# A change to a kernel

A Trainium2 kernel in raw Bass. Each change is traced through the code before it is run; then its result is given, and at the end why.

## The inputs

From the reference program:

~~~python
kernel_name = 'mk_gnn_preln_d2_gnn_r8_d529f2'
~~~

The reference program's inputs, by name, type and shape:

~~~text
x: float32 [6250, 512]
src: int32 [100000]
dst: int32 [100000]
L0_gnn_W: float32 [8, 512, 64]
L0_gnn_att_w: float32 [8, 128]
L1_gnn_norm1_g: float32 [512]
L1_gnn_norm1_b: float32 [512]
L1_gnn_norm2_g: float32 [512]
L1_gnn_norm2_b: float32 [512]
L1_gnn_W_conv: float32 [512, 512]
L1_gnn_b_conv: float32 [512]
L1_gnn_Wq: float32 [512, 512]
L1_gnn_Wk: float32 [512, 512]
L1_gnn_Wv: float32 [512, 512]
L1_gnn_Wo: float32 [512, 512]
L1_gnn_proj: float32 [256, 64]
~~~

## The kernel

This version passes the check below. Parts that the changes do not touch are left out, as marked.

~~~python
from contextlib import ExitStack
import concourse.bass as bass
from concourse import mybir
P = 128
F32 = mybir.dt.float32
BF16 = mybir.dt.bfloat16
I32 = mybir.dt.int32
I16 = mybir.dt.int16
ALU = mybir.AluOpType
ACT = mybir.ActivationFunctionType
AX_X = mybir.AxisListType.X
N = 6250
E = 100000
D = 512
KD = D // P
H, O = 8, 64
TILES = (N + P - 1) // P
LAST = N - (TILES - 1) * P
ACC_W = D + H
# ... lines 20 to 23 left out
BIG = 1e30
COLS = 1024
ROW_BITS = 10
# ... lines 27 to 34 left out
assert EDGE_ROWS * EDGE_COLS == E and 2 * PAD_COLS >= LOT - 1 and 2 * TILES <= P and P * COLS == 1 << ALL_BITS
SB = COLS // P
LOTS = SB // 2
ROWS = -(-(E + TILES * (LOT - 1)) // COLS)
GROUP = 16
GROUPS = -(-ROWS // GROUP)
ROWS_G = GROUPS * GROUP
OFF = 128.0
SHADOW = 2
assert ROWS % SHADOW == 0
# ... lines 45 to 50 left out
class Steps:
    def __init__(self, sem, names):
        self.sem, self.names, self.n = sem, list(names), 0
        self.at = {name: i + 1 for i, name in enumerate(self.names)}
        assert len(self.at) == len(self.names)
    def done(self, instruction, name):
        assert self.names[self.n] == name, (self.names[self.n], name)
# ... lines 58 to 61 left out
def build(nc, x, src, dst, W0, att_w, norm1_g, norm1_b, norm2_g, norm2_b, W_conv, b_conv, Wq, Wk, Wv, Wo, proj, out):
    with ExitStack() as ctx:
# ... lines 64 to 69 left out
        v, s, g, pet = nc.vector, nc.scalar, nc.gpsimd, nc.tensor
# ... lines 71 to 77 left out
        acc = sb("acc", [P, TILES, ACC_W], F32)
        gathered_ad = sb("gathered_ad", [P, SB, ROWS_G, H], F32)
        keys = sb("keys", [P, 2, COLS], F32)
        wk = sb("wk", [P, 2, COLS], F32)
        minorA = sb("minorA", [P, SB, P], I16)
        minorB = sb("minorB", [P, SB, P], I16)
        nodeA = sb("nodeA", [P, SB, P], BF16)
        nodeB = sb("nodeB", [P, SB, P], BF16)
        lastA = sb("lastA", [P, SB, P], BF16)
        tables = sb("tables", [P, 2, LOTS, P], I32)
        tileA = tables[0:1, 0, :, :]
        tileB = tables[0:1, 1, :, :]
        rows = sb("rows", [P, SB, D], F32)
        rows2 = sb("rows2", [P, SB // 2, D], F32)
        onehot = sb("onehot", [P, 2, SB, P], F32)
# ... lines 93 to 106 left out
        alphas = sb("alphas", [P, TILES, 2 * H], F32)
        maxd = sb("maxd", [P, TILES, H], F32)
        Wa = sb("Wa", [P, KD, 2 * H], F32)
        stat = sb("stat", [P, 4, TILES], F32)
        idx = sb("idx", [P, 2, SB], I32)
        zbuf = sb("zbuf", [P, 6, SB, H], F32)
        staged_ad = sb("staged_ad", [P, SB, H], F32)
        wts = sb("wts", [P, 2, SB, H], F32)
        small = sb("small", [P, 96], F32)
        keyX, keyY = keys[:, 0, :], keys[:, 1, :]
        wk1, wk2 = wk[:, 0, :], wk[:, 1, :]
        acc_flat = acc[:, :, :].rearrange("p t w -> p (t w)")
# ... lines 119 to 122 left out
        rows_flat = rows[:, :, :].rearrange("p a b -> p (a b)")
        oh_flat = onehot[:, :, :, :].rearrange("p a b c -> p (a b c)")
        W4 = rows_flat[:, 0:KD * D].rearrange("p (k h o) -> p k h o", k=KD, h=H)
        Wprod = rows_flat[:, KD * D:2 * KD * D].rearrange("p (k h o) -> p k h o", k=KD, h=H)
        attb = oh_flat[:, 0:H * 2 * O].rearrange("p (h a o) -> p h a o", h=H, a=2)
        hbuf = ad_flat[:, 0:2 * D].rearrange("p (a d) -> p a d", a=2)
        hTbuf = ad_flat[:, 2 * D:4 * D].rearrange("p (a d) -> p a d", a=2)
        fbuf = ad_flat[:, 4 * D:6 * D].rearrange("p (a d) -> p a d", a=2)
        junk = ad_flat[:, 6 * D:8 * D].rearrange("p (a d) -> p a d", a=2)
        mask = rows_flat[:, 0:COLS]
        runmax = rows_flat[:, COLS:2 * COLS]
        runmaxE = rows_flat[:, 2 * COLS:2 * COLS + SB * GROUP * (H + 1)].rearrange("p (b r h) -> p b r h", b=SB, r=GROUP)
# ... lines 135 to 138 left out
        def row_bufs(*places):
            pairs = [place[:, 2 * D * n:2 * D * (n + 1)] for place, count in places for n in range(count)]
            assert len(pairs) == 2 * LOTS
            return pairs
        rows_p2 = row_bufs((rows_flat, 4), (keys_flat, 2), (rows2_flat, 2))
# ... lines 144 to 148 left out
        psD = pb("psD", [P, 512], F32)
        psE = pb("psE", [P, 512], F32)
        consts = sem("consts")
        keys_loaded = sem("keys_loaded")
        keys_loaded2 = sem("keys_loaded2")
        w0_loaded = sem("w0_loaded")
        x_loaded = sem("x_loaded")
# ... lines 156 to 166 left out
        hT_ps = sem("hT_ps")
        hT_ready = sem("hT_ready")
        feat_ps = sem("feat_ps")
# ... lines 170 to 181 left out
        ad_kept = sem("ad_kept")
        adT = sem("adT")
        scanned = sem("scanned")
        scanT = sem("scanT")
        last_ready = sem("last_ready")
        slotmax = sem("slotmax")
        taken = sem("taken")
        look_ready = sem("look_ready")
# ... lines 190 to 196 stand in the diff
            at ^= sum(range(1, ROW_BITS + 1)) & 1
            for m in range(ROW_BITS + 1, ALL_BITS + 1):
                n, at = n + 1, at ^ 1
                for js in (m - ROW_BITS, ROW_BITS):
                    plan.append((n, at))
                    n, at = n + 1 + 2 * js, at ^ (js & 1)
            return plan, n, at
# ... lines 204 to 211 stand in the diff
        onehotT_ready = sem("onehotT_ready")
        look_ps = sem("look_ps")
        zstep = sem("zstep")
        w_ready = sem("w_ready")
        idx2 = sem("idx2")
        rows_arrived = [[sem(f"rows_arrived{q}{u}") for u in range(2)] for q in range(2)]
        onehot_ready = sem("onehot_ready")
        weighted = sem("weighted")
        lot_ps = sem("lot_ps")
        lot_added = sem("lot_added")
        LOT_CREDIT, ADD_CREDIT = 2 * LOTS, 2
# ... lines 223 to 239 left out
        zeros8 = small[:, 8:16]
        def tail_sync(sp):
# ... lines 242 to 244 left out
            with sp.Fori(0, ROWS // 2) as i:
                for q in range(2):
                    sp.wait_ge(spread_ps, i * 2 + (q + 1))
                    sp.dma_start(bcast_row[:, q, :], slot_nodes[bass.ds(i * 2 + (q + 2), 1), :]).then_inc(row_loaded[q], 16)
            for q in range(2):
                sp.wait_ge(row_loaded[q], 16 * (1 + ROWS // 2))
            sp.wait_ge(lot_added, ADD_CREDIT + ROWS * LOTS)
# ... lines 252 to 255 left out
            def store_x1(i, q):
                sp.wait_ge(x1_ready, i * 2 + (q + 1))
                sp.dma_start(x1_table[bass.ds(i * (2 * P) + q * P, P), :],
                             acc[:, bass.ds(i * 2 + q, 1), 0:D].rearrange("p a d -> p (a d)")).then_inc(x1_stored, 16)
            with sp.Fori(0, DENSE_PAIRS - 1) as i:
                for q in range(2):
                    store_x1(i, q)
                    sp.dma_start(xin[:, q, :], x[bass.ds(i * (2 * P) + (2 + q) * P, P), :]).then_inc(x_in[q], 16)
            for q in range(2):
                store_x1(DENSE_PAIRS - 1, q)
            sp.wait_ge(x1_ready, TILES)
            sp.dma_start(x1_table[(TILES - 1) * P:TILES * P, :], acc[:, TILES - 1, 0:D]).then_inc(x1_stored, 16)
            with sp.Fori(0, DENSE_PAIRS) as i:
                for q in range(2):
                    sp.wait_ge(h1_ready, i * 4 + (2 * q + 1))
                    sp.dma_start(h1_table[bass.ds(i * (2 * P) + q * P, P), :], hout[:, q, 0, :]).then_inc(h1_stored[q], 16)
# ... lines 272 to 274 left out
        def gather_rows(pool, table, bufs, idx_sem, lot_sem, arrived):
            with pool.Fori(0, ROWS // 2) as i:
                for q in range(2):
                    pool.wait_ge(idx_sem, i * 2 + (q + 1))
                    for hf in range(2):
                        pool.wait_ge(lot_sem, i * 8 + (4 * q + 2 * hf + 2 + LOT_CREDIT - 2 * LOTS))
# ... lines 281 to 290 left out
        def tail_scalar(act, link, links):
            def put_indices(minor_t, r, q, signal):
                s.copy(idx[:, q, :], minor_t[:, :, bass.ds(r, 1)].rearrange("p b a -> p (b a)")).then_inc(signal, 1)
# ... lines 294 to 298 left out
            def nodes(q):
                s.copy(nodes_all[:, q, :], psC[:, :]).then_inc(nodes_ready, 1)
            def weights(q):
                s.activation(wts[:, q, :, :], zbuf[:, 3 * q + 2, :, :], ACT.Exp).then_inc(w_ready, 1)
# ... lines 303 to 311 left out
            with act.Fori(0, ROWS // 2) as i:
# ... lines 313 to 321 left out
            s.activation(stat[:, 2, :], var1, ACT.Sqrt, bias=small[:, 0:1]).then_inc(var1_ready, 1)
            act.wait_ge(rstd1_ready, 1)
            def make_h1(t, q):
                s.activation(hout[:, q, 0, :], acc[:, bass.ds(t, 1), 0:D].rearrange("p a d -> p (a d)"), ACT.Relu,
                             scale=stat[:, 3, bass.ds(t, 1)], bias=stat[:, 1, bass.ds(t, 1)]).then_inc(h1_ready, 1)
# ... lines 327 to 330 left out
            with act.Fori(1, DENSE_PAIRS) as i:
# ... lines 332 to 337 left out
            act.wait_ge(h1_stored[0], 16 * DENSE_PAIRS)
            make_h1(TILES - 1, 0)
            tail2_scalar(act, link, links, put_indices, next_indices)
        def tail_vector(dve, link, links):
# ... lines 342 to 344 left out
            def make_onehot(node_t, r, q, signal):
                v.tensor_tensor(onehot[:, q, :, :], iota_row[:, :].unsqueeze(1).broadcast_to([P, SB, P]),
                                node_t[:, :, bass.ds(r, 1)].broadcast_to([P, SB, P]), ALU.is_equal).then_inc(signal, 1)
            def zops(k, r, q, zbase):
                ps = (psD, psE)[q][:, 0:SB * 2 * H].rearrange("p (b c) -> p b c", c=2 * H)
                z = [zbuf[:, 3 * q + n, :, :] for n in range(3)]
                if k > 0:
                    dve.wait_ge(zstep, zbase + k)
                if k == 0:
                    v.tensor_tensor(z[0], ps[:, :, 0:H],
                                    gathered_ad[:, :, bass.ds(r, 1), :].rearrange("p b a h -> p b (a h)"),
                                    ALU.add).then_inc(zstep, 1)
                elif k == 1:
                    v.scalar_tensor_tensor(z[1], z[0], SLOPE, z[0], ALU.mult, ALU.max).then_inc(zstep, 1)
                elif k == 2:
                    v.tensor_tensor(z[0], z[1], ps[:, :, H:2 * H], ALU.subtract).then_inc(zstep, 1)
                else:
                    v.tensor_scalar(z[2], z[0], 0.0, None, ALU.min).then_inc(zstep, 1)
            def weigh(a, q):
                pair = rows_p2[4 * q + a].rearrange("p (x o) -> p x o", o=O)
                v.tensor_tensor(pair, pair, wts[:, q, 2 * a:2 * a + 2, :].rearrange("p b h -> p (b h)").unsqueeze(2)
                                .broadcast_to([P, 2 * H, O]), ALU.mult).then_inc(weighted, 1)
            def add_lot(a, tile, psum, width):
                d = acc[:, bass.ds(tile, 1), 0:width].rearrange("p a d -> p (a d)")
                v.tensor_tensor(d, d, psum[:, 0:width], ALU.add).then_inc(lot_added, 1)
# ... lines 370 to 381 left out
            def row(i, q, last=False):
                r1, q1, zb = i * 2 + (q + 1), 1 - q, i * 8 + (4 * q + 4)
                def add(a, t):
# ... lines 385 to 387 left out
                def tile_of(a):
                    return dve.value_load(tileA[0:1, a, bass.ds(i * 2 + q, 1)], min_val=0, max_val=TILES - 1)
# ... lines 390 to 418 left out
            dve.wait_ge(lot_added, ADD_CREDIT + ROWS * LOTS)
# ... lines 420 to 423 left out
            def make_x1(t, q, xt, base):
                row = acc[:, bass.ds(t, 1), 0:D].rearrange("p a (h o) -> p (a h) o", h=H)
                row_flat = acc[:, bass.ds(t, 1), 0:D].rearrange("p a d -> p (a d)")
                v.tensor_tensor(row, row, maxd[:, bass.ds(t, 1), :].rearrange("p a h -> p (a h)").unsqueeze(2)
                                .broadcast_to([P, H, O]), ALU.mult).then_inc(dve_link, 1)
                dve.wait_ge(dve_link, base + 1)
                v.scalar_tensor_tensor(row_flat, row_flat, 0.0, xt, ALU.max, ALU.add).then_inc(x1_ready, 1)
                dve.wait_ge(x1_ready, t + 1)
                dve.sem_inc(hold, 1)
                v.bn_stats(bnst[:, bass.ds(t, 1), :].rearrange("p a c -> p (a c)"), row_flat).then_inc(normed, 1)
# ... lines 434 to 448 left out
            v.scalar_tensor_tensor(var1, dif1, 0.25, var1, ALU.mult, ALU.add).then_inc(moments, 1)
            dve.wait_ge(var1_ready, 1)
            link(v.reciprocal(stat[:, 3, :], stat[:, 2, :]))
            v.scalar_tensor_tensor(stat[:, 1, :], mean1, -0.5, stat[:, 3, :], ALU.mult, ALU.mult).then_inc(rstd1_ready, 1)
            tail2_vector(dve, link, links, make_onehot, add_lot)
        def tail_tensor(pe):
# ... lines 455 to 459 left out
            def tile_of(a, r):
                return pe.value_load(tileA[0:1, a, bass.ds(r, 1)], min_val=0, max_val=TILES - 1)
# ... lines 462 to 469 left out
            def lot(a, q, r):
                psum, tiles = (psA, psB)[a % 2], []
# ... lines 472 to 489 left out
            with pe.Fori(0, ROWS // 2) as i:
                for q in range(2):
# ... lines 492 to 495 left out
                    tiles = []
# ... lines 497 to 637 left out
        def tail2_sync(sp):
            sp.wait_ge(lot_added, ADD_CREDIT + ROWS * LOTS)
# ... lines 640 to 646 left out
            for q in range(2):
                sp.wait_ge(h1_stored[q], 16 * (DENSE_PAIRS + 1 - q))
# ... lines 649 to 662 left out
            for vector, place in ((norm2_g, g2row), (norm2_b, b2row)):
                sp.dma_start(place, row_of(vector).broadcast_to([P, D])).then_inc(g2_loaded, 16)
            sp.wait_ge(lot1_added, ADD_CREDIT + ROWS * LOTS)
# ... lines 666 to 672 left out
            with sp.Fori(0, DENSE_PAIRS - 1) as i:
                for q in range(2):
                    sp.wait_ge(y_ready, i * 2 + (q + 1))
                    sp.dma_start(h_in[:, q, :], h1_table[bass.ds(i * (2 * P) + (2 + q) * P, P), :]).then_inc(hc_in[q], 16)
# ... lines 677 to 683 left out
            with sp.Fori(0, QUADS - 1) as i:
                for q in range(4):
                    sp.wait_ge(out_ready, i * 4 + (q + 1))
                    sp.dma_start(out[bass.ds(i * (4 * P) + q * P, P), :], obuf[:, q, :]).then_inc(out_stored[q], 16)
                    sp.dma_start(x1buf[:, q, :], x1_table[bass.ds(i * (4 * P) + (4 + q) * P, P), :]).then_inc(x1_in[q], 16)
# ... lines 689 to 698 left out
        def tail2_gpsimd(pool):
            for q in range(2):
                pool.wait_ge(h1_stored[q], 16 * (DENSE_PAIRS + 1 - q))
# ... lines 702 to 704 left out
            pool.wait_ge(lot1_added, ADD_CREDIT + ROWS * LOTS)
# ... lines 706 to 708 left out
            def add_y(q, n=P):
                g.tensor_tensor(ysum[0:n, :], ysum[0:n, :], ybuf[0:n, q, :], ALU.add).then_inc(y_summed, 1)
                g.tensor_tensor(ysum2[0:n, :], ysum2[0:n, :], ysq[0:n, q, :], ALU.add).then_inc(y_summed, 1)
# ... lines 712 to 721 left out
            def shift_x1(q, loads):
                pool.wait_ge(x1_in[q], loads)
                pool.sem_inc(hold, 1)
                g.tensor_tensor(x1buf[:, q, :], x1buf[:, q, :], shift2, ALU.add).then_inc(shifted, 1)
# ... lines 726 to 729 left out
        def tail2_scalar(act, link, links, put_indices, next_indices):
# ... lines 731 to 775 left out
            s.activation(sd_c, var_c, ACT.Sqrt, bias=small[:, 0:1]).then_inc(bn1_sd, 1)
# ... lines 777 to 779 left out
            def turn_out(t, q, first=False):
# ... lines 781 to 783 left out
                s.copy(aggT[:, q, :], psC[:, q * 512:(q + 1) * 512]).then_inc(aggT_ready, 1)
            def keep_y(t, q, first=False):
                act.wait_ge(y_ready, t + 1)
                act.sem_inc(hold, 1)
                s.copy(acc[:, bass.ds(t, 1), 0:D].rearrange("p a d -> p (a d)"), ybuf[:, q, :]).then_inc(y_kept, 1)
# ... lines 789 to 802 left out
            s.activation(sd2, scale2, ACT.Sqrt, bias=small[:, 0:1]).then_inc(bn2_sd, 1)
        def tail2_vector(dve, link, links, make_onehot, add_lot):
# ... lines 805 to 900 left out
            with dve.Fori(0, ROWS // 2) as i:
                for q in range(2):
                    tiles = [dve.value_load(tileB[0:1, a, bass.ds(i * 2 + q, 1)], min_val=0, max_val=TILES - 1)
                             for a in range(LOTS)]
                    for a in range(LOTS):
# ... lines 906 to 911 left out
                        v.tensor_tensor(d, d, (psA, psB)[a % 2][:, 0:D + 1], ALU.add).then_inc(lot1_added, 1)
            dve.wait_ge(lot1_added, ADD_CREDIT + ROWS * LOTS)
            v.tensor_scalar(indc, acc[:, :, D], 1.0, None, ALU.min).then_inc(deg_ready, 1)
# ... lines 915 to 919 left out
            v.tensor_copy(indT, psD[0:TILES, 0:P]).then_inc(ind_ready, 1)
            def average(t, q, first=False):
                if not first:
                    dve.wait_ge(aggT_ps, t - 1)
                v.tensor_scalar(aggn[:, q, :], acc[:, bass.ds(t, 1), 0:D].rearrange("p a d -> p (a d)"),
                                rdeg[:, bass.ds(t, 1)], None, ALU.mult).then_inc(aggn_ready, 1)
# ... lines 926 to 935 left out
            for t in range(NT):
                link(make_y(t, t, 16, True))
                v.tensor_tensor(ybuf[:, t, :], ybuf[:, t, :], hattn[:, t, :], ALU.add).then_inc(y_ready, 1)
# ... lines 939 to 943 left out
            for q in range(2):
                make_y(TILES - 3 + q, q, 16 * DENSE_PAIRS).then_inc(y_ready, 1)
                if q == 0:
                    average(TILES - 1, 0)
            make_y(TILES - 1, 0, 16 * (DENSE_PAIRS + 1)).then_inc(y_ready, 1)
# ... lines 949 to 964 left out
            def finish(t, q, stores):
                dve.sem_inc(hold, 1)
                v.tensor_tensor(tbuf[:, q, :], acc[:, bass.ds(t, 1), 0:D].rearrange("p a d -> p (a d)"), scale2,
                                ALU.mult).then_inc(scaled, 1)
                dve.wait_ge(scaled, t + 1)
                dve.wait_ge(shifted, t + 1)
                if stores is not None:
                    dve.wait_ge(out_stored[q], stores)
                v.tensor_tensor(obuf[:, q, :], tbuf[:, q, :], x1buf[:, q, :], ALU.add).then_inc(out_ready, 1)
# ... lines 974 to 979 left out
        def tail2_tensor(pe):
            done = SPE.done
            pe.wait_ge(hA_loaded, 16)
            for k in range(KD):
                for t in range(NT):
                    ins = pet.transpose(psA[:, k * MAXN + t * P:k * MAXN + (t + 1) * P], hA[:, t, k * P:(k + 1) * P], ident[:, :])
            done(ins, "hT")
            pe.wait_ge(proj_loaded, 32)
            for t in range(MT):
                ins = pet.transpose(psE[:, t * P:(t + 1) * P], proj_s[:, t, :, :].rearrange("p u d -> p (u d)"), ident[:, :])
# ... lines 990 to 992 left out
            for w, ps, name in ((Wq_s, psB, "qT"), (Wk_s, psC, "kT")):
                for j in range(KD):
                    for k in range(KD):
                        ins = pet.matmul(ps[:, j * MAXN:(j + 1) * MAXN], w[:, k, j * P:(j + 1) * P], hT[:, k, :],
# ... lines 997 to 999 left out
            for t, ps in enumerate((psD, psE)):
                if t == 1:
                    SACT.wait(pe, "projT")
                for k in range(KD):
                    ins = pet.matmul(ps[:, :], hT[:, k, t * P:(t + 1) * P], Wv_s[:, k, :], start=(k == 0), stop=(k == KD - 1))
# ... lines 1005 to 1007 left out
            for n in range(2):
                for j in range(KD):
                    for t in range(NT):
                        c = n * 16 + 4 * j + t
                        at = n * KD * MAXN + j * MAXN + t * P
                        ins = pet.matmul(psD[:, c:c + 3:2], squares[:, at:at + P], half[:, :], start=True, stop=True)
# ... lines 1014 to 1016 left out
            def features(tT, h, name):
                j, o = h // 2, DH * (h % 2)
                for t in range(NT):
                    ins = pet.matmul(half_bank(h)[:, t * M:(t + 1) * M], tT[o:o + DH, j, t * P:(t + 1) * P],
# ... lines 1021 to 1028 left out
            done(pet.transpose(psC[0:H, 0:P], mxk, ident[:, :]), "kmT")
            SDVE.wait(pe, "kmd")
            done(pet.matmul(psC[:, 512:512 + H], ones_mat[0:H, :], kmd[0:H, :], start=True, stop=True), "kmB")
            SACT.wait(pe, f"uk{H - 1}")
            features(qT, 0, "uq")
            for h in hs:
# ... lines 1035 to 1040 left out
                for mt in range(MT):
                    c = h % 2 * 256 + mt * (DH + 1)
                    for t in range(NT):
                        ins = pet.matmul(psD[:, c:c + DH + 1], uk[:, h, t, mt * P:(mt + 1) * P], values[:, t, h, :],
# ... lines 1045 to 1051 left out
                for mt in range(MT):
                    for t in range(NT):
                        c = h % 2 * 512 + mt * MAXN + t * P
                        ins = pet.transpose(psC[:, c:c + P], qf[:, h % 2, t, mt * P:(mt + 1) * P], ident[:, :])
# ... lines 1056 to 1059 left out
                for t in range(NT):
                    c = h % 2 * 256 + t * (DH + 1)
                    for mt in range(MT):
                        ins = pet.matmul(psE[:, c:c + DH + 1], qfT[:, h % 2, mt, t * P:(t + 1) * P], kvs[:, h % 2, mt, :],
# ... lines 1064 to 1067 left out
            for k in range(KD):
                for t in range(NT):
                    ins = pet.transpose(psA[:, k * MAXN + t * P:k * MAXN + (t + 1) * P], attn[:, t, k * P:(k + 1) * P], ident[:, :])
# ... lines 1071 to 1073 left out
            for t in range(NT):
                for k in range(KD):
                    ins = pet.matmul(psB[:, t * 512:(t + 1) * 512], hT[:, k, t * P:(t + 1) * P], Wo_s[:, k, :],
# ... lines 1077 to 1079 left out
            done(pet.matmul(psD[:, :], select_last, hattn[:, NT - 1, :], start=True, stop=True), "last")
            pe.wait_ge(bn1_shift, 1)
            pe.wait_ge(Wc_loaded, 16)
            for k in range(KD):
                ins = pet.matmul(psE[0:1, :], shift_c[:, k:k + 1], Wc_s[:, k, :], start=(k == 0), stop=(k == KD - 1))
            ins.then_inc(bn1_ps, 1)
            pe.sem_inc(lot1_ps, LOT_CREDIT)
            with pe.Fori(0, ROWS // 2) as i:
                for q in range(2):
                    pe.wait_ge(onehot1_ready, i * 2 + (q + 1))
                    for a in range(LOTS):
# ... lines 1091 to 1094 left out
                        for b in (2 * a, 2 * a + 1):
                            pet.matmul(psum[:, 0:D], onehot[:, q, b, :], rows_l1[4 * q + a][:, b % 2 * D:(b % 2 + 1) * D],
                                       start=(b % 2 == 0), stop=(b % 2 == 1))
                        for b in (2 * a, 2 * a + 1):
                            ins = pet.matmul(psum[:, D:D + 1], onehot[:, q, b, :], ones[:, :],
# ... lines 1100 to 1102 left out
            pet.transpose(psD[0:TILES, 0:P], indc, ident[:, :]).then_inc(ind_ps, 1)
            def turn(t, q, first=False):
                pe.wait_ge(aggn_ready, t + 1)
                if not first:
                    pe.wait_ge(aggT_ready, t - 1)
                for k in range(KD):
                    ins = pet.transpose(psC[:, q * 512 + k * P:q * 512 + (k + 1) * P], aggn[:, q, k * P:(k + 1) * P], ident[:, :])
                ins.then_inc(aggT_ps, 1)
            def convolve(t, q, first=False):
                pe.wait_ge(aggT_ready, t + 1)
                if not first:
                    pe.wait_ge(y_ready, t - 1)
                for k in range(KD):
                    pet.matmul(psA[:, q * 512:(q + 1) * 512], aggT[:, q, k * P:(k + 1) * P], Wc_s[:, k, :],
                               start=(k == 0), stop=False)
                pet.matmul(psA[:, q * 512:(q + 1) * 512],
                           ind_rows.rearrange("p (t n) -> p t n", n=P)[:, bass.ds(t, 1), :].rearrange("p a n -> p (a n)"),
# ... lines 1120 to 1127 left out
            with pe.Fori(1, DENSE_PAIRS) as i:
# ... lines 1129 to 1133 left out
            for n, total in enumerate((ysum, ysum2)):
                ins = pet.matmul(psA[:, n * 512:(n + 1) * 512], ones_mat, total, start=True, stop=True)
            ins.then_inc(total_ps, 1)
        N_CONST = 12
        @block.sync
        def _(sp):
            def load_keys(order, signal):
                for edge_end, place in zip(order, (wk1, wk2)):
# ... lines 1142 to 1155 stand in the diff
                for q in range(2):
                    sp.wait_ge(feat_ready, i * 2 + (q + 1))
                    sp.dma_start(feat_table[bass.ds(i * (2 * P) + q * P, P), :], fbuf[:, q, :]).then_inc(feat_stored[q], 16)
            sp.wait_ge(feat_ready, TILES)
            sp.dma_start(feat_table[(TILES - 1) * P:TILES * P, :], fbuf[:, 0, :]).then_inc(feat_stored[0], 16)
            sp.dma_start(ad_table.rearrange("(t p) h -> p t h", p=P), alphas[:, :, H:2 * H]).then_inc(ad_stored, 16)
            sp.wait_ge(fields, 1)
            sp.dma_start(slot_nodes, oh_flat.bitcast(BF16)[:, 0:COLS]).then_inc(slots_stored, 16)
# ... lines 1164 to 1167 left out
        def _(pool):
# ... lines 1169 to 1174 left out
            const(g.memset(acc[:, TILES - 1, 0:D], 0.0))
            const(g.memset(ident[:, :], 0.0))
            const(g.memset(spread, 0.0), wait=True)
            const(g.affine_select(out=ident[:, :], in_=ident[:, :], compare_op=ALU.not_equal, fill=1.0, base=0,
                                  pattern=[[-1, P]], channel_multiplier=1))
            sp3 = spread.rearrange("p (r h) -> p r h", h=H)
            const(g.affine_select(out=sp3, in_=sp3, compare_op=ALU.not_equal, fill=1.0, base=0,
                                  pattern=[[-1, P], [0, H]], channel_multiplier=1))
            const(g.iota(part[:, 0:1], [[0, 1]], base=0, channel_multiplier=1))
            const(g.iota(iota_pad[:, :], [[1, PAD_COLS]], base=0, channel_multiplier=0,
                         allow_small_or_imprecise_dtypes=True))
            const(g.iota(iota_row[:, :], [[1, P]], base=0, channel_multiplier=0, allow_small_or_imprecise_dtypes=True))
            const(g.iota(iota_col[:, :], [[0, 1]], base=0, channel_multiplier=1, allow_small_or_imprecise_dtypes=True))
            const(g.memset(staged_ad[:, :, :], 0.0))
            const(g.memset(onesb[:, :], 1.0))
            const(g.memset(small[:, 0:1], LN_EPS))
            assert c[0] == N_CONST
            pool.wait_ge(ad_stored, 16)
            with pool.Fori(0, ROWS_G) as r:
# ... lines 1194 to 1202 left out
        def _(act):
# ... lines 1204 to 1209 left out
            act.wait_ge(x_loaded, 16 * 5)
            def statistics(function, column):
                for t in range(TILES):
                    if t >= 2:
                        act.wait_ge(act_link, links[0] - 1)
                    s.activation(junk[:, t % 2, :], acc[:, t, 0:D], function,
# ... lines 1216 to 1220 left out
            for t in range(TILES):
                if t >= 2:
                    act.wait_ge(act_link, links[0] - 1)
                s.activation(junk[:, t % 2, :], acc[:, t, 0:D], ACT.Square, bias=stat[:, 1, t:t + 1],
                             accum_out=stat[:, 2, t:t + 1]).then_inc(act_link, 1)
                links[0] += 1
            act.wait_ge(act_link, links[0])
            s.activation(stat[:, 3, :], stat[:, 2, :], ACT.Sqrt, scale=1.0 / D, bias=small[:, 0:1]).then_inc(var_ready, 1)
            act.wait_ge(rstd_ready, 1)
# ... lines 1230 to 1238 stand in the diff
                    act.wait_ge(feat_stored[q], stores * 16)
                    act.sem_inc(hold, 1)
# ... lines 1241 to 1257 stand in the diff
            for hf in range(2):
                s.copy(idx[:, 0, 4 * hf:4 * hf + 4], minorA[:, 4 * hf:4 * hf + 4, 0]).then_inc(idx1, 1)
            with act.Fori(0, ROWS_G) as r:
                for hf in range(2):
                    bs = slice(4 * hf, 4 * hf + 4)
                    act.wait_ge(ad_arrived[hf], r * 64 + 64)
                    act.sem_inc(hold, 1)
                    s.copy(gathered_ad[:, bs, bass.ds(r, 1), :].rearrange("p b a h -> p b (a h)"),
# ... lines 1266 to 1268 left out
                    s.copy(idx[:, 0, bs], minorA[:, bs, bass.ds(r + 1, 1)].rearrange("p b a -> p (b a)")).then_inc(idx1, 1)
            tail_scalar(act, link, links)
        @block.vector
        def _(dve):
# ... lines 1273 to 1288 left out
            for k in range(ALL_BITS - ROW_BITS):
                link(v.tensor_scalar(signi[:, k + 1:k + 2], part[:, 1:2], k, 1, ALU.logical_shift_right, ALU.bitwise_and))
            link(v.tensor_scalar(signs[:, :], signi[:, :], -2.0, 1.0, ALU.mult, ALU.add))
            link(v.tensor_scalar(padc[:, 0:1], part[:, 3:4], float(PAD_COLS), None, ALU.mult))
            link(v.tensor_scalar(padc[:, 1:2], part[:, 2:3], float(P), float(P - 1 - NO_NODE), ALU.mult, ALU.add))
            link(v.tensor_scalar(iota_pad[:, :], iota_pad[:, :], padc[:, 0:1], None, ALU.add))
            steps = [0]
            def prepare(turn):
                major = wk1[0:EDGE_ROWS, 0:EDGE_COLS].bitcast(I32)
                minor = wk2[0:EDGE_ROWS, 0:EDGE_COLS].bitcast(I32)
                key = keyX.bitcast(I32)
                edge_key = key[0:EDGE_ROWS, 0:EDGE_COLS]
                link(v.tensor_scalar(edge_key, major, P.bit_length() - 1, None, ALU.logical_shift_right))
                link(v.tensor_copy(keyY[0:EDGE_ROWS, 0:EDGE_COLS], edge_key))
                link(v.memset(count[:, :, :], 0.0))
                thrown = keyX.bitcast(BF16).rearrange("p (a c) -> p a c", a=2)
                for j in range(TILES):
                    if j >= 2:
                        dve.wait_ge(dve_link, links[0] - 1)
                    v.tensor_scalar(thrown[0:EDGE_ROWS, j % 2, 0:EDGE_COLS], keyY[0:EDGE_ROWS, 0:EDGE_COLS], float(j),
                                    None, ALU.is_equal, ALU.add,
                                    accum_out=count[0:EDGE_ROWS, j, 0:1]).then_inc(dve_link, 1)
                    links[0] += 1
                dve.wait_ge(dve_link, links[0])
                v.tensor_copy(count[:, :, 1:2], count[:, :, 0:1]).then_inc(counted, 1)
                link(v.memset(key, (NO_NODE << SHIFT) | MINOR_MASK | KEY_BASE))
                link(v.tensor_scalar(edge_key, major, SHIFT, KEY_BASE, ALU.logical_shift_left, ALU.bitwise_or))
                link(v.tensor_tensor(edge_key, edge_key, minor, ALU.bitwise_or))
                dve.wait_ge(pads_known, turn)
                link(v.tensor_scalar(padi[:, 0:1], psD[:, 0:1], -1.0, float(1 << ALL_BITS), ALU.mult, ALU.add))
                link(v.tensor_scalar(padi[:, 1:2], padi[:, 0:1], LOT - 1, None, ALU.bitwise_and))
                link(v.tensor_copy(padc[:, 2:3], padi[:, 1:2]))
                pads = keyY[:, EDGE_COLS:COLS]
                link(v.tensor_scalar(pads, iota_pad[:, :], padc[:, 2:3], padc[:, 1:2], ALU.is_lt, ALU.mult))
                link(v.tensor_scalar(pads.bitcast(I32), pads, float(NO_NODE), None, ALU.add))
                link(v.tensor_scalar(key[:, EDGE_COLS:COLS], pads.bitcast(I32), SHIFT, MINOR_MASK | KEY_BASE,
                                     ALU.logical_shift_left, ALU.bitwise_or))
                v.tensor_scalar(keyY, keyX, signs[:, 0:1], None, ALU.mult).then_inc(sort_step, 1)
                steps[0] += 1
            def stage(j, mirror, source, target):
                dve.wait_ge(sort_step, steps[0])
                def halves(buf):
                    w = buf.rearrange("p (n two h) -> p n two h", two=2, h=1 << j)
# ... lines 1332 to 1336 left out
                    steps[0] += 1
                    dve.wait_ge(sort_step, steps[0])
                    a = copied
                v.tensor_tensor(low, a, b, ALU.min).then_inc(sort_step, 1)
                v.tensor_tensor(high, a, b, ALU.max).then_inc(sort_step, 1)
                steps[0] += 2
            psA_all = psA[:, :]
# ... lines 1344 to 1354 stand in the diff
                    v.tensor_scalar(bufs[at ^ 1], bufs[at], signs[:, m - ROW_BITS:m - ROW_BITS + 1], None,
                                    ALU.mult).then_inc(sort_step, 1)
                    steps[0] += 1
                    at ^= 1
                    for js in (range(m - ROW_BITS - 1, -1, -1), range(ROW_BITS - 1, -1, -1)):
                        assert plan[n] == (steps[0], at), (plan[n], steps[0], at)
                        n += 1
# ... lines 1362 to 1367 left out
            def wait_rstd():
                dve.wait_ge(var_ready, 1)
                link(v.reciprocal(stat[:, 3, :], stat[:, 3, :]))
                v.tensor_tensor(stat[:, 1, :], stat[:, 1, :], stat[:, 3, :], ALU.mult).then_inc(rstd_ready, 1)
            def slot_fields(sorted_keys, other, minor_t, node_t, tile_t, turns, with_last):
# ... lines 1373 to 1377 left out
                link(v.tensor_scalar(other, other.bitcast(I32), float(MINOR_MASK), OFF, ALU.is_equal, ALU.mult))
                link(v.tensor_tensor(wk2, other, seg, ALU.add))
                if with_last:
# ... lines 1381 to 1385 left out
                    v.scalar_tensor_tensor(wk1, same[:, 1:COLS + 1], OFF, wk2, ALU.mult, ALU.add).then_inc(fields, 1)
                else:
                    v.tensor_copy(small[:, 1:2], small[:, 0:1]).then_inc(fields, 1)
                dve.wait_ge(fieldsT, turns)
                bitsT = psA[:, :].bitcast(I32)
                link(v.tensor_scalar(seg, bitsT, MINOR_MASK, None, ALU.bitwise_and))
                link(v.tensor_copy(minor_t[:, :, :].rearrange("p b r -> p (b r)"), seg))
                link(v.tensor_scalar(tile_t,
                                     bitsT[0:1, :].rearrange("p (a two r) -> p a two r", two=2, r=P)[:, :, 0, :],
                                     SHIFT + 7, 63, ALU.logical_shift_right, ALU.bitwise_and))
                link(v.tensor_scalar(tile_t, tile_t, float(TILES - 1), None, ALU.min))
# ... lines 1397 to 1402 stand in the diff
                ins = v.tensor_reduce(Wa[:, :, a * H:(a + 1) * H], Wprod, AX_X, ALU.add)
                if a == 0:
# ... lines 1405 to 1412 stand in the diff
            dve.wait_ge(slots_stored, 16)
            v.memset(small[:, 3:4], 0.0).then_inc(keysB_free, 1)
            dve.wait_ge(keys_loaded2, 32)
            prepare(2)
            kB, other = sort(CROSSINGS, planB)
            slot_fields(kB, other, minorB, nodeB, tileB, 2, False)
            v.memset(small[:, 4:5], 0.0).then_inc(sortB_done, 1)
            dve.wait_ge(feat_ready, TILES)
# ... lines 1421 to 1426 stand in the diff
                v.tensor_tensor_scan(runmax, mask, psA[:, :], 0.0, ALU.add, ALU.max).then_inc(scanned, 1)
                dve.wait_ge(scanT, gr + 1)
                link(v.tensor_copy(runmaxE[:, :, :, 0:H], psC[:, :].rearrange("p (b r h) -> p b r h", b=SB, r=GROUP)))
                with dve.Fori(0, GROUP // 2) as i:
                    for q in range(2):
# ... lines 1432 to 1457 stand in the diff
            dve.wait_ge(ad_stored, 16)
            link(v.scalar_tensor_tensor(c_part, maxd[:, :, :], SLOPE, maxd[:, :, :], ALU.mult, ALU.max))
            rest = wk2[:, 0:TILES * 2 * H].rearrange("p (t c) -> p t c", c=2 * H)
            link(v.tensor_copy(look[:, :, 0, :], alphas[:, :, :]))
            link(v.tensor_tensor(rest, alphas[:, :, :], look[:, :, 0, :], ALU.subtract))
            link(v.tensor_copy(look[:, :, 1, :], rest))
            link(v.tensor_tensor(rest, rest, look[:, :, 1, :], ALU.subtract))
# ... lines 1465 to 1467 left out
        def _(pe):
            pe.wait_ge(consts, N_CONST)
            def cross(plan, n):
                step, at = plan[n]
                pe.wait_ge(sort_step, step)
                for b in range(SB):
                    ins = pet.transpose(psA[:, b * P:(b + 1) * P], keys[:, at, b * P:(b + 1) * P], ident[:, :])
                ins.then_inc(turned, 1)
            def count_pads(turn):
# ... lines 1477 to 1483 stand in the diff
                for k in range(KD):
# ... lines 1485 to 1490 stand in the diff
                for k in range(KD):
                    pet.matmul(psB[:, q * D:(q + 1) * D], hTbuf[:, q, k * P:(k + 1) * P],
                               W4[:, k, :, :].rearrange("p h o -> p (h o)"), start=(k == 0), stop=(k == KD - 1))
                for k in range(KD):
                    ins = pet.matmul(psE[:, 32 * q:32 * q + 16], hTbuf[:, q, k * P:(k + 1) * P], Wa[:, k, :],
                                     start=(k == 0), stop=(k == KD - 1))
# ... lines 1497 to 1516 stand in the diff
                if with_last:
                    pe.wait_ge(feat_ready, TILES)
                for source, target in ((keys[:, at, :], psA), (wk2, psB)) + (((wk1, psC),) if with_last else ()):
                    for b in range(SB):
                        ins = pet.transpose(target[:, b * P:(b + 1) * P], source[:, b * P:(b + 1) * P], ident[:, :])
                ins.then_inc(fieldsT, 1)
            turn_fields(atA, 1, True)
            count_pads(2)
            pe.wait_ge(slotsA, 1)
            for n in range(CROSSINGS):
# ... lines 1527 to 1529 left out
            for gr in range(GROUPS):
                pe.wait_ge(ad_kept, 2 * GROUP * (gr + 1))
                for b in range(SB):
                    ins = pet.transpose(psA[:, b * P:(b + 1) * P],
                                        gathered_ad[:, b, gr * GROUP:(gr + 1) * GROUP, :].rearrange("p r h -> p (r h)"),
                                        ident[:, :])
                ins.then_inc(adT, 1)
                for c in range(2):
                    ins = pet.matmul(psB[:, c * 512:(c + 1) * 512], spread[:, gr * P:(gr + 1) * P],
                                     same[:, c * 512:(c + 1) * 512], start=True, stop=True)
                ins.then_inc(adT, 1)
                pe.wait_ge(scanned, gr + 1)
                for b in range(SB):
                    ins = pet.transpose(psC[:, b * P:(b + 1) * P], runmax[:, b * P:(b + 1) * P], ident[:, :])
                ins.then_inc(scanT, 1)
                with pe.Fori(0, GROUP // 2) as i:
                    for q in range(2):
                        pe.wait_ge(last_ready, i * 2 + (gr * GROUP + q + 1))
                        for b in range(SB):
                            ins = pet.matmul((psD, psE)[q][:, b * (H + 1):(b + 1) * (H + 1)], onehot[:, q, b, :],
                                             runmaxE[:, b, bass.ds(i * 2 + q, 1), :].rearrange("p a h -> p (a h)"),
# ... lines 1551 to 1556 left out
def kernel(**inputs):
# ... lines 1558 to 1563 left out
    for name in _INS:
        a = _np.ascontiguousarray(inputs[name])
        arrays[f"in_{name}_dram"] = a
        args.append(nc.dram_tensor(f"in_{name}_dram", a.shape, _mybir.dt.from_np(a.dtype), kind="ExternalInput").ap())
    args.append(nc.dram_tensor("out_0_dram", (N, D), _mybir.dt.float32, kind="ExternalOutput").ap())
# ... lines 1569 to 1571 left out
~~~

## The check

Each version is built for the chip and then run in the instruction-level simulator with its race detector on. The run must end, and the outputs must be finite and agree with the reference within bounds. A version can fail by a data race, a semaphore race, a deadlock, NaN or inf, wrong values, a read of memory that it has not written, or a refusal by the build. The simulator fills memory that was never written with NaN and refuses most reads of bytes that still belong to an earlier tile.

## Change 1, to the kernel above

~~~diff
--- before.py
+++ after.py
@@ -190,7 +190,8 @@
         done = sem("done")
         DENSE_PAIRS = TILES // 2
         CROSSINGS = 2 * (ALL_BITS - ROW_BITS)
-        share = [DENSE_PAIRS * (c + 1) // CROSSINGS for c in range(CROSSINGS)]
+        EARLY = 4
+        share = [EARLY + (DENSE_PAIRS - EARLY) * c // (CROSSINGS - 1) for c in range(CROSSINGS)]
         def sort_plan(start):
             n, at, plan = start + 1, 1, []
             n += 2 * sum(range(1, ROW_BITS + 1))
@@ -204,8 +205,6 @@
         planA, stepsA, atA = sort_plan(0)
         planB, stepsB, atB = sort_plan(stepsA)
         block = ctx.enter_context(nc.Block())
-        def zbuf_small(q):
-            return rows_flat[:, 3500 + 64 * q:3564 + 64 * q].rearrange("p (b h) -> p b h", h=H)
         row_loaded = [sem("row_loaded0"), sem("row_loaded1")]
         spread_ps = sem("spread_ps")
         nodes_ready = sem("nodes_ready")
@@ -1142,14 +1141,15 @@
                     sp.dma_start(place[0:EDGE_ROWS, 0:EDGE_COLS].bitcast(I32),
                                  edge_end.rearrange("(p c) -> p c", c=EDGE_COLS)).then_inc(signal, 16)
             load_keys((src, dst), keys_loaded)
-            for a in range(0, TILES - 1, 12):
-                sp.dma_start(acc[:, a:a + 12, 0:D],
-                             x[a * P:(a + 12) * P, :].rearrange("(t p) d -> p t d", p=P)).then_inc(x_loaded, 16)
             for k in range(KD):
                 sp.dma_start(W4[:, k, :, :], W0[:, k * P:(k + 1) * P, :].rearrange("h p o -> p h o")).then_inc(w0_loaded, 16)
             sp.dma_start(attb.rearrange("p h a o -> p (h a o)"),
                          att_w.rearrange("h a -> (h a)").rearrange("(u c) -> u c", u=1).broadcast_to([P, H * 2 * O])
                          ).then_inc(w0_loaded, 16)
+            sp.wait_ge(keys_loaded, 32)
+            for a in range(0, TILES - 1, 12):
+                sp.dma_start(acc[:, a:a + 12, 0:D],
+                             x[a * P:(a + 12) * P, :].rearrange("(t p) d -> p t d", p=P)).then_inc(x_loaded, 16)
             sp.wait_ge(consts, N_CONST)
             sp.dma_start(acc[0:LAST, TILES - 1, 0:D], x[(TILES - 1) * P:N, :]).then_inc(x_loaded, 16)
             with sp.Fori(0, DENSE_PAIRS) as i:
@@ -1230,9 +1230,12 @@
             def make_h(t, q):
                 s.activation(hbuf[:, q, :], acc[:, bass.ds(t, 1), 0:D].rearrange("p a d -> p (a d)"), ACT.Relu,
                              scale=stat[:, 3, bass.ds(t, 1)], bias=stat[:, 1, bass.ds(t, 1)]).then_inc(h_ready, 1)
-            def evacuate(t, q, stores):
+            def copy_hT(t, q, first=False):
                 act.wait_ge(hT_ps, t + 1)
+                if not first:
+                    act.wait_ge(feat_ps, t - 1)
                 s.copy(hTbuf[:, q, :], psC[:, q * D:(q + 1) * D]).then_inc(hT_ready, 1)
+            def copy_feat(t, q, stores):
                 act.wait_ge(feat_ps, t + 1)
                 s.copy(alphas[:, bass.ds(t, 1), :], psE[:, 32 * q:32 * q + 16].rearrange("p (a c) -> p a c", a=1))
                 if stores is not None:
@@ -1241,17 +1244,22 @@
                 s.copy(fbuf[:, q, :], psB[:, q * D:(q + 1) * D]).then_inc(feat_ready, 1)
             make_h(0, 0)
             make_h(1, 1)
-            evacuate(0, 0, None)
-            act.wait_ge(hT_ps, 1)
+            copy_hT(0, 0, True)
             make_h(2, 0)
-            evacuate(1, 1, None)
-            with act.Fori(1, DENSE_PAIRS) as i:
-                for q in range(2):
-                    act.wait_ge(hT_ps, i * 2 + q)
+            for t in range(2):
+                copy_hT(t + 1, 1 - t, t == 0)
+                make_h(t + 3, 1 - t)
+                copy_feat(t, t, None)
+            with act.Fori(1, DENSE_PAIRS - 1) as i:
+                for q in range(2):
+                    copy_hT(i * 2 + (q + 1), 1 - q)
                     act.sem_inc(hold, 1)
-                    make_h(i * 2 + (q + 1), 1 - q)
-                    evacuate(i * 2 + q, q, i)
-            evacuate(TILES - 1, 0, DENSE_PAIRS)
+                    make_h(i * 2 + (q + 3), 1 - q)
+                    copy_feat(i * 2 + q, q, i)
+            for t in range(TILES - 3, TILES):
+                if t + 1 < TILES:
+                    copy_hT(t + 1, (t + 1) % 2)
+                copy_feat(t, t % 2, t // 2)
             act.wait_ge(slotsA, 1)
             act.wait_ge(feat_stored[0], 16 * (DENSE_PAIRS + 1))
             act.wait_ge(feat_stored[1], 16 * DENSE_PAIRS)
@@ -1344,11 +1352,11 @@
             def sort(turns, plan, between=None):
                 bufs, at = (keyX, keyY), 1
                 for m in range(1, ROW_BITS + 1):
+                    if between and m == ROW_BITS - 2:
+                        between()
                     for j in range(m - 1, -1, -1):
                         stage(j, j == m - 1 and j > 0, bufs[at], bufs[at ^ 1])
                         at ^= 1
-                if between:
-                    between()
                 n = 0
                 for m in range(ROW_BITS + 1, ALL_BITS + 1):
                     dve.wait_ge(sort_step, steps[0])
@@ -1397,6 +1405,8 @@
                 link(v.tensor_copy(node_t[:, :, :].rearrange("p b r -> p (b r)"), psB[:, :]))
                 if with_last:
                     link(v.tensor_copy(lastA[:, :, :].rearrange("p b r -> p (b r)"), psC[:, :]))
+            dve.wait_ge(keys_loaded, 32)
+            prepare(1)
             dve.wait_ge(w0_loaded, 16 * 5)
             for a in range(2):
                 link(v.tensor_tensor(Wprod, W4, attb[:, :, a, :].unsqueeze(1).broadcast_to([P, KD, H, O]), ALU.mult))
@@ -1405,8 +1415,6 @@
                     link(ins)
                 else:
                     ins.then_inc(Wa_ready, 1)
-            dve.wait_ge(keys_loaded, 32)
-            prepare(1)
             kA, other = sort(0, planA, wait_rstd)
             slot_fields(kA, other, minorA, nodeA, tileA, 1, True)
             v.memset(small[:, 2:3], 0.0).then_inc(slotsA, 1)
@@ -1421,6 +1429,10 @@
             link(v.memset(acc_flat, 0.0))
             link(v.memset(maxd[:, :, :], -BIG))
             link(v.memset(runmaxE, 1.0))
+            slot_ps = [ps[:, 0:SB * (H + 1)].rearrange("p (b h) -> p b h", h=H + 1) for ps in (psD, psE)]
+            pen = [small[:, 8 + 8 * q:16 + 8 * q] for q in range(2)]
+            both = [zbuf[:, q, :, :] for q in range(2)]
+            lotmax = [small[:, 24 + 32 * q:56 + 32 * q].rearrange("p (a h) -> p a h", h=H) for q in range(2)]
             for gr in range(GROUPS):
                 dve.wait_ge(adT, 2 * gr + 2)
                 link(v.tensor_scalar(mask, psB[:, :], BIG, -BIG, ALU.mult, ALU.add))
@@ -1432,26 +1444,29 @@
                         v.tensor_tensor(onehot[:, q, :, :], iota_row[:, :].unsqueeze(1).broadcast_to([P, SB, P]),
                                         lastA[:, :, bass.ds(i * 2 + (gr * GROUP + q), 1)].broadcast_to([P, SB, P]),
                                         ALU.is_equal).then_inc(last_ready, 1)
+                    def tile_of(a, q):
+                        return dve.value_load(tileA[0:1, a, bass.ds(i * 2 + (gr * GROUP + q), 1)],
+                                              min_val=0, max_val=TILES - 1)
+                    base = gr * GROUP * 7
+                    tiles = [[tile_of(a, 0) for a in range(LOTS)], []]
                     for q in range(2):
-                        ps = (psD, psE)[q][:, 0:SB * (H + 1)].rearrange("p (b h) -> p b h", h=H + 1)
-                        pen = small[:, 8 + 8 * q:16 + 8 * q]
-                        both = zbuf_small(q)
                         dve.wait_ge(slotmax, i * 2 + (gr * GROUP + q + 1))
-                        v.tensor_scalar(pen, ps[:, :, H], BIG, -BIG, ALU.mult, ALU.add).then_inc(taken, 1)
-                        base = gr * GROUP * 7 + q * 7
-                        dve.wait_ge(taken, i * 14 + (base + 1))
-                        v.tensor_tensor(both, ps[:, :, 0:H], pen.unsqueeze(2).broadcast_to([P, SB, H]),
+                        v.tensor_scalar(pen[q], slot_ps[q][:, :, H], BIG, -BIG, ALU.mult, ALU.add).then_inc(taken, 1)
+                    for q in range(2):
+                        dve.wait_ge(taken, i * 14 + (base + q + 1))
+                        v.tensor_tensor(both[q], slot_ps[q][:, :, 0:H], pen[q].unsqueeze(2).broadcast_to([P, SB, H]),
                                         ALU.add).then_inc(taken, 1)
-                        dve.wait_ge(taken, i * 14 + (base + 2))
-                        pair = both.rearrange("p (a two) h -> p a two h", two=2)
-                        lotmax = small[:, 24 + 32 * q:56 + 32 * q].rearrange("p (a h) -> p a h", h=H)
-                        v.tensor_tensor(lotmax, pair[:, :, 0, :], pair[:, :, 1, :], ALU.max).then_inc(taken, 1)
+                    for q in range(2):
+                        dve.wait_ge(taken, i * 14 + (base + q + 3))
+                        pair = both[q].rearrange("p (a two) h -> p a two h", two=2)
+                        v.tensor_tensor(lotmax[q], pair[:, :, 0, :], pair[:, :, 1, :], ALU.max).then_inc(taken, 1)
+                    for q in range(2):
                         for a in range(LOTS):
-                            t = dve.value_load(tileA[0:1, a, bass.ds(i * 2 + (gr * GROUP + q), 1)],
-                                               min_val=0, max_val=TILES - 1)
-                            dve.wait_ge(taken, i * 14 + (base + 3 + a))
-                            m = maxd[:, bass.ds(t, 1), :].rearrange("p a h -> p (a h)")
-                            v.tensor_tensor(m, m, lotmax[:, a, :], ALU.max).then_inc(taken, 1)
+                            dve.wait_ge(taken, i * 14 + (base + 4 * q + a + 6))
+                            m = maxd[:, bass.ds(tiles[q][a], 1), :].rearrange("p a h -> p (a h)")
+                            v.tensor_tensor(m, m, lotmax[q][:, a, :], ALU.max).then_inc(taken, 1)
+                            if q == 0:
+                                tiles[1].append(tile_of(a, 1))
             dve.wait_ge(taken, GROUPS * GROUP * 7)
             c_part = alphas[:, :, H:2 * H]
             link(v.tensor_tensor(maxd[:, :, :], alphas[:, :, 0:H], maxd[:, :, :], ALU.add))
@@ -1477,7 +1492,7 @@
                 pe.wait_ge(counted, turn)
                 pet.matmul(psD[:, 0:1], count[:, :, :].rearrange("p a b -> p (a b)"), ones[:, :],
                            start=True, stop=True).then_inc(pads_known, 1)
-            def dense(t, q, first):
+            def turn_h(t, q, first=False):
                 pe.wait_ge(h_ready, t + 1)
                 if not first:
                     pe.wait_ge(hT_ready, t - 1)
@@ -1485,6 +1500,7 @@
                     ins = pet.transpose(psC[:, q * D + k * P:q * D + (k + 1) * P], hbuf[:, q, k * P:(k + 1) * P],
                                         ident[:, :])
                 ins.then_inc(hT_ps, 1)
+            def project(t, q, first=False):
                 pe.wait_ge(hT_ready, t + 1)
                 if not first:
                     pe.wait_ge(feat_ready, t - 1)
@@ -1497,20 +1513,21 @@
                 ins.then_inc(feat_ps, 1)
             count_pads(1)
             pe.wait_ge(Wa_ready, 1)
-            done_pairs = 0
+            turn_h(0, 0, True)
+            turn_h(1, 1, True)
+            project(0, 0, True)
+            turn_h(2, 0)
+            project(1, 1, True)
+            done_pairs = 1
             for n in range(CROSSINGS):
+                with pe.Fori(done_pairs, share[n]) as i:
+                    for q in range(2):
+                        turn_h(i * 2 + (q + 1), 1 - q)
+                        project(i * 2 + q, q)
+                done_pairs = share[n]
                 cross(planA, n)
-                upto = share[n]
-                if done_pairs == 0 and upto > 0:
-                    dense(0, 0, True)
-                    dense(1, 1, True)
-                    done_pairs = 1
-                if upto > done_pairs:
-                    with pe.Fori(done_pairs, upto) as i:
-                        for q in range(2):
-                            dense(i * 2 + q, q, False)
-                    done_pairs = upto
-            dense(TILES - 1, 0, False)
+            assert done_pairs == DENSE_PAIRS
+            project(TILES - 1, 0)
             def turn_fields(at, turn, with_last):
                 pe.wait_ge(sort_step, (stepsA, stepsB)[turn - 1])
                 pe.wait_ge(fields, (2, 3)[turn - 1])
~~~

### Trace

1. The hunks in diff order.
 - `share` is recomputed with `EARLY = 4`.
 - `zbuf_small` is removed.
 - On the sync queue, the W0 and `attb` loads move ahead of x, and `sp.wait_ge(keys_loaded, 32)` is added before the x loads.
 - On ScalarE, `evacuate` is split into `copy_hT` (psC to `hTbuf`) and `copy_feat` (psE to `alphas`, psB to `fbuf`), with new loops.
 - `sort` calls `between` at m = 8.
 - `prepare(1)` moves ahead of the Wa computation.
 - The slot-maximum loop is interleaved over q. It uses `pen`, `both` in `zbuf`, `lotmax` and the semaphore `taken`.
 - On TensorE, `dense` is split into `turn_h` and `project`, and dense work now runs before each `cross`.

2. Constants. TILES = 49 and DENSE_PAIRS = 24. P * COLS = 2^17 gives ALL_BITS = 17, so CROSSINGS = 14. `share[c] = 4 + 20*c//13` gives 4, 5, 7, 8, … 24. Each value exceeds the one before, so no `Fori` is empty, and the assert `done_pairs == DENSE_PAIRS` holds.

3. TensorE tile coverage. The prologue runs turn_h 0, 1, project 0, turn_h 2, project 1. Trip i=1 gives turn_h 3, project 2, turn_h 4, project 3. Trip i=12 gives turn_h 25, project 24, turn_h 26, project 25. Trip i=23 gives turn_h 47, project 46, turn_h 48, project 47. `project(48, 0)` ends it. Every tile occurs once with parity t%2.

4. ScalarE coverage.
 - make_h: 0, 1, 2, 3, 4, then the loop i=1..22 covers 5..48.
 - copy_hT: 0, 1, 2, then 3..46, then the tail covers 47 and 48.
 - copy_feat: 0, 1, then 2..45, then 46, 47, 48 with stores 23, 23, 24.
 Each store count equals the number of earlier stores in that q, so the `fbuf` wait is right.

5. Can the two queues wait on each other? turn_h(2) needs h_ready 3 and hT_ready 1. ScalarE issues copy_hT(0) on hT_ps 1 and then make_h(2), with no feat wait. copy_hT(1, first) needs hT_ps 2, and copy_feat(0) needs feat_ps 1 from project(0), which needs hT_ready 1. copy_hT(2) needs hT_ps 3 and feat_ps 1. In a middle trip, t=24: copy_hT(25) needs turn_h(25), issued before project(24), and feat_ps 24. make_h(27) follows, then copy_feat(24) on feat_ps 25. project(24) needs hT_ready 25 and feat_ready 23, both met earlier. At the end copy_hT(48) needs hT_ps 49 and feat_ps 47, and project(47) needs hT_ready 48. No cycle appears.

6. Buffer reuse in the dense stage. hbuf slot (t+3)%2 was last read by turn_h(t+1); copy_hT(t+1) waited for hT_ps t+2 first. `hTbuf` is covered by the new `act.wait_ge(feat_ps, t - 1)`: copy_hT(t) overwrites what project(t-2) read. psC bank q is rewritten by turn_h(t) only after hT_ready t-1, and psB bank q only after feat_ready t-1. These four are ordered.

7. psE needs more care. Both q slices, `psE[:, 32 * q:32 * q + 16]`, lie in one 2 KiB bank. Formerly hT copy t+1 came after the feature copies of t, so project(t+1) could not run beside the `alphas` read of t. Now copy_hT(t+1) comes first, and project(t+1) waits only for hT_ready t+2 and feat_ready t. No semaphore orders its psE matmuls against the ScalarE read of the other slice.
 The bytes are disjoint: columns 0–15 and 32–47. The `start` matmul clears written bits and not data, as the Trainium skill's PSUM page says, and no accumulation group is left open in the other slice, so values survive. That page also makes a simultaneous access by two engines to one bank and quadrant an error.

8. Can those accesses coincide? After feat_ps t+1, TensorE must do four transposes and four 512-column psB matmuls of project(t+1) before its first psE matmul. ScalarE then has at most two 512-wide operations ahead of the small read of t, unless an earlier `feat_stored` wait holds it. In ordinary timing the read is over first. This is a residual hazard only if order is demanded for the whole bank.

9. DVE and `prepare(1)`. It waits for keys_loaded and for pads_known 1. TensorE runs count_pads(1) before its Wa_ready wait, so the new order does not cycle. x now waits for the keys, and nothing in the key load needs x. x_loaded still counts 4 + 1 loads, matching `16 * 5`; w0_loaded counts 4 + 1. The place of `count` is in left-out lines.

10. `between` at m = 8 waits for var_ready, which depends on the x loads and ScalarE. It adds to `links` and not to `steps`, so the `plan[n]` assert still matches. TensorE does dense pairs before `cross(planA, 0)`, needing rstd_ready, which DVE signals before it reaches any crossing. No deadlock here. Dense work uses psB, psC and psE, while crossings use psA; `turn_fields` waits for feat_ready TILES before touching psB and psC.

11. The `taken` count with base b: pen0 and pen1 make 1, 2. both0 and both1 wait for 1, 2 and make 3, 4. lotmax waits for 3, 4 and makes 5, 6. maxd q=0 waits for 6..9, q=1 for 10..13, making 14. Eight trips give 112 = GROUP * 7, so base of the next group agrees. maxd updates stay serial even if two tiles are equal.

12. Reuse in that loop. The next pen0 comes after both0, which has been waited for. The final maxd may still read lotmax[1], but that buffer is rewritten only after the next trip's waits, which pass its increment. `zbuf[:, q]` is written before it is read, and the later use follows the final `taken` wait. psD and psE are separate banks; their rewrite needs last_ready of the next trip, after the reads. small 8:24 and 24:88 do not overlap.

13. `tile_of` loads at most about four or five live values, while `tail2_vector` already holds four. tileA was written in `slot_fields`, earlier on the same queue. Operands are VectorE with one PSUM input and SBUF partners, which is legal.

14. Weighing: coverage, counts and waits close. The riskiest new access is the psE matmul of project(t+1) beside the `alphas` copy of t. Disjoint slices, and feat_ready t-1 for the same slice, close it byte-wise; bank-wise it is not closed by a semaphore. The forecast is a pass, with a data race in psE the main alternative.

Verdict before the run: it passes the check (chance of passing: 62 in 100).

### Result

The version failed with a data race.

~~~text
PsumBankConflict: PSUM bank conflict (core 0): Activation READ(psE) and the earlier PE WRITE(psE) both use PSUM bank 7, partitions 0-31, and nothing orders them: the earlier instruction is PE instruction #29 and engine Activation is only synchronized with PE instructions through #17.
Prior Instruction I-5932 :  PE Matmult out=[dt.float32@psE_set+32:[[512, 128], [1, 16]]] in=[dt.float32@Wa_set+48:[[64, 128], [1, 16]], dt.float32@gathered_ad_set+1920:[[7168, 128], [1, 128]]] start_tensor_calc=False stop_tensor_calc=True tile_size=(128, 128) tile_position=(0, 0)  update:S[feat_ps]++1
Current Instruction I-896 : ACT TensorCopy wait:S[feat_ps]>=1 out=[dt.float32@alphas_set:[[784, 128], [1, 16]]] in=[dt.float32@psE_set:[[512, 128], [1, 16]]] 
~~~

## Trying a fix

Step 7 found it: PE #29 is the last psE matmul of `project(1, 1)`, at `psE+32`; Activation's `alphas` read of tile 0 waits `feat_ps` 1, hence #17, the end of `project(0, 0)`. Both use bank 7. Separate banks per parity mend it; psD is free.

~~~diff
--- before.py
+++ after.py
@@ -1238,5 +1238,5 @@
             def copy_feat(t, q, stores):
                 act.wait_ge(feat_ps, t + 1)
-                s.copy(alphas[:, bass.ds(t, 1), :], psE[:, 32 * q:32 * q + 16].rearrange("p (a c) -> p a c", a=1))
+                s.copy(alphas[:, bass.ds(t, 1), :], (psD, psE)[q][:, 0:16].rearrange("p (a c) -> p a c", a=1))
                 if stores is not None:
                     act.wait_ge(feat_stored[q], stores * 16)
@@ -1509,5 +1509,5 @@
                                W4[:, k, :, :].rearrange("p h o -> p (h o)"), start=(k == 0), stop=(k == KD - 1))
                 for k in range(KD):
-                    ins = pet.matmul(psE[:, 32 * q:32 * q + 16], hTbuf[:, q, k * P:(k + 1) * P], Wa[:, k, :],
+                    ins = pet.matmul((psD, psE)[q][:, 0:16], hTbuf[:, q, k * P:(k + 1) * P], Wa[:, k, :],
                                      start=(k == 0), stop=(k == KD - 1))
                 ins.then_inc(feat_ps, 1)
~~~

Adjacent tiles now use different banks, and reuse by the same parity follows `feat_ready` t-1. The new risk is psD's pad count: its first read precedes `Wa_ready`, and `count_pads(2)` follows the wait for `feat_ready` TILES. Both are ordered, and no semaphore count or allocation changes. A later fault hidden by this early stop, or a left-out use of psD, remains possible, but a pass is likely. Chance of passing: 86 in 100.

The patched version passed the check.

The run confirms that the two parities' small matmuls and reads no longer conflict, though the patched version was not run on a chip. The patch cures the fault, adds no wait and keeps the whole change. Its price is that psD is now shared with the pad count. The try's "psD is free" is too broad: that count's read comes before `Wa_ready`, and that no left-out line uses psD meanwhile was a guess that the passing run bears out. No other printed place needs mending.

## Why change 1 failed

The deciding rule is the bank rule of the Trainium skill's PSUM page: order two engines' accesses by bank and quadrant, not by byte. In the passing kernel `evacuate(0, ...)` copied `alphas` before `evacuate(1, ...)` copied hT, so hT_ready held back the later matmuls.

On a chip the page says a coincident access raises an error and mostly returns wrong read data; nothing here forbids coincidence, though whether these two coincide is not run.

The trace in hindsight. Step 7 reached the fault and recalled the bank rule. Step 8 then dismissed it with "In ordinary timing the read is over first", and step 14 called it "bank-wise it is not closed by a semaphore" yet forecast a pass. It was assumed that likely timing counts as order and that disjoint bytes soften the rule. The check lists a race detector, and a race needs only that no wait joins the two accesses.

Step 8's bound, "at most two 512-wide operations", is also false: project(0) needs only `copy_hT(0)`, so after feat_ps 1 `make_h(2)`, `copy_hT(1)` and `make_h(3)` may all still stand ahead of the first read.

To carry over. When a change moves an engine's signalling copy ahead of its PSUM read, find the semaphore that orders that read against every other engine's read or write of the same bank and quadrant, disjoint columns included. If only timing separates them, it is a race.
